# Re-layout of the softmax row maxima: split-maximum buffer, its transposes through PSUM, the copy to SBUF and the DMAs into the query rows

A Trainium2 kernel in raw Bass, reviewed for correctness before it was run.

## The reference

~~~python
import numpy as np
import jax
import jax.numpy as jnp
def _softmax(x, axis=-1):
    return jax.nn.softmax(x, axis=axis)
def _gelu(x):
    return jax.nn.gelu(x, approximate=True)
def _silu(x):
    return jax.nn.silu(x)
def _sigmoid(x):
    return jax.nn.sigmoid(x)
def _layernorm(x, axis=-1, eps=1e-05):
    m = jnp.mean(x, axis=axis, keepdims=True)
    v = jnp.var(x, axis=axis, keepdims=True)
    return (x - m) / jnp.sqrt(v + eps)
def _scatter_add(tgt, idx, src, axis=0):
    return tgt.at[idx].add(src)
def _segment_sum(src, seg, n):
    return jax.ops.segment_sum(src, seg, n)
kernel_name = 'mk_audio_tower_d1_tok_audfeat512_r4_606d0a'
def setup_inputs(seed: int=0):
    np.random.seed(seed)
    _w = jnp.asarray
    def _rec_inputs():
        import jax
        import jax.numpy as jnp
        _rk = jax.random.key(seed)
        x = -3.53888e-05 + 1.00021 * jax.random.normal(jax.random.fold_in(_rk, 1), (16, 750, 23), jnp.float32)
        return x
    x = _rec_inputs()
    def _L0_tok_setup():
        import jax, jax.numpy as jnp
        import numpy as np
        CONTEXT = 5
        DILATION = 1
        BN_EPS = 1e-05
        def _tdnn_forward(x, W, b, gamma, beta):
            B, T, D = x.shape
            L = T - (CONTEXT - 1) * DILATION
            frames = jnp.stack([jax.lax.dynamic_slice_in_dim(x, k * DILATION, L, axis=1) for k in range(CONTEXT)], axis=2)
            patches = frames.reshape(B, L, CONTEXT * D)
            y = jnp.einsum('blf,of->blo', patches, W) + b
            y = jax.nn.relu(y)
            mean = jnp.mean(y, axis=(0, 1))
            var = jnp.var(y, axis=(0, 1))
            y = (y - mean) * jax.lax.rsqrt(var + BN_EPS) * gamma + beta
            return y
        key = jax.random.key(seed)
        k1, k2, k3 = jax.random.split(key, 3)
        B, T, D, O = (64, 1024, 23, 128)
        x = jax.random.normal(k1, (B, T, D), dtype=jnp.float32)
        fan_in = D * CONTEXT
        bound = 1.0 / np.sqrt(fan_in)
        W = jax.random.uniform(k2, (O, fan_in), dtype=jnp.float32, minval=-bound, maxval=bound)
        b = jax.random.uniform(k3, (O,), dtype=jnp.float32, minval=-bound, maxval=bound)
        gamma = jnp.ones((O,), dtype=jnp.float32)
        beta = jnp.zeros((O,), dtype=jnp.float32)
        return {'x': x, 'W': W, 'b': b, 'gamma': gamma, 'beta': beta}
    _L0_tok_all = _L0_tok_setup()
    _L0_tok_in = {k: v for k, v in _L0_tok_all.items() if k in ('W', 'b', 'gamma', 'beta')}
    del _L0_tok_all
    def _L0_attn_setup():
        import jax, jax.numpy as jnp
        import numpy as np
        N_HEAD = 8
        def _split_heads(x, n_head):
            b, s, c = x.shape
            return x.reshape(b, s, n_head, c // n_head).transpose(0, 2, 1, 3)
        key = jax.random.key(seed)
        ks = jax.random.split(key, 5)
        D = 128
        q = jax.random.normal(ks[0], (2, 1024, D), dtype=jnp.float32)
        s = 0.02
        Wq = jax.random.normal(ks[1], (D, D), dtype=jnp.float32) * s
        Wk = jax.random.normal(ks[2], (D, D), dtype=jnp.float32) * s
        Wv = jax.random.normal(ks[3], (D, D), dtype=jnp.float32) * s
        Wo = jax.random.normal(ks[4], (D, D), dtype=jnp.float32) * s
        z = jnp.zeros((D,), dtype=jnp.float32)
        return {'q': q, 'Wq': Wq, 'bq': z, 'Wk': Wk, 'bk': z, 'Wv': Wv, 'bv': z, 'Wo': Wo, 'bo': z}
    _L0_attn_all = _L0_attn_setup()
    _L0_attn_in = {k: v for k, v in _L0_attn_all.items() if k in ('Wq', 'bq', 'Wk', 'bk', 'Wv', 'bv', 'Wo', 'bo')}
    del _L0_attn_all
    def _L0_ffn_setup():
        import jax, jax.numpy as jnp
        import numpy as np
        B, S, D = (8, 1024, 128)
        H = 512
        O = 128
        E = 8
        TOP_K = 1
        key = jax.random.key(seed)
        ks = jax.random.split(key, 8)
        sc = 0.02
        return {'x': jax.random.normal(ks[0], (B, S, D), dtype=jnp.float32), 'Wr': jax.random.normal(ks[1], (D, E), dtype=jnp.float32) * sc, 'br': jnp.zeros((E,), dtype=jnp.float32), 'W1': jax.random.normal(ks[2], (E, D, H), dtype=jnp.float32) * sc, 'b1': jnp.zeros((E, H), dtype=jnp.float32), 'W2': jax.random.normal(ks[3], (E, H, O), dtype=jnp.float32) * sc, 'b2': jnp.zeros((E, O), dtype=jnp.float32)}
    _L0_ffn_all = _L0_ffn_setup()
    _L0_ffn_in = {k: v for k, v in _L0_ffn_all.items() if k in ('Wr', 'br', 'W1', 'b1', 'W2', 'b2')}
    del _L0_ffn_all
    return {'x': x, 'L0_tok_W': _L0_tok_in['W'], 'L0_tok_b': _L0_tok_in['b'], 'L0_tok_gamma': _L0_tok_in['gamma'], 'L0_tok_beta': _L0_tok_in['beta'], 'L0_attn_Wq': _L0_attn_in['Wq'], 'L0_attn_bq': _L0_attn_in['bq'], 'L0_attn_Wk': _L0_attn_in['Wk'], 'L0_attn_bk': _L0_attn_in['bk'], 'L0_attn_Wv': _L0_attn_in['Wv'], 'L0_attn_bv': _L0_attn_in['bv'], 'L0_attn_Wo': _L0_attn_in['Wo'], 'L0_attn_bo': _L0_attn_in['bo'], 'L0_ffn_Wr': _L0_ffn_in['Wr'], 'L0_ffn_br': _L0_ffn_in['br'], 'L0_ffn_W1': _L0_ffn_in['W1'], 'L0_ffn_b1': _L0_ffn_in['b1'], 'L0_ffn_W2': _L0_ffn_in['W2'], 'L0_ffn_b2': _L0_ffn_in['b2']}
def reference(x, L0_tok_W, L0_tok_b, L0_tok_gamma, L0_tok_beta, L0_attn_Wq, L0_attn_bq, L0_attn_Wk, L0_attn_bk, L0_attn_Wv, L0_attn_bv, L0_attn_Wo, L0_attn_bo, L0_ffn_Wr, L0_ffn_br, L0_ffn_W1, L0_ffn_b1, L0_ffn_W2, L0_ffn_b2):
    import jax
    import jax.numpy as jnp
    def _L0_tok_ref(x, W, b, gamma, beta):
        import jax, jax.numpy as jnp
        import numpy as np
        CONTEXT = 5
        DILATION = 1
        BN_EPS = 1e-05
        def _tdnn_forward(x, W, b, gamma, beta):
            B, T, D = x.shape
            L = T - (CONTEXT - 1) * DILATION
            frames = jnp.stack([jax.lax.dynamic_slice_in_dim(x, k * DILATION, L, axis=1) for k in range(CONTEXT)], axis=2)
            patches = frames.reshape(B, L, CONTEXT * D)
            y = jnp.einsum('blf,of->blo', patches, W) + b
            y = jax.nn.relu(y)
            mean = jnp.mean(y, axis=(0, 1))
            var = jnp.var(y, axis=(0, 1))
            y = (y - mean) * jax.lax.rsqrt(var + BN_EPS) * gamma + beta
            return y
        return _tdnn_forward(x, W, b, gamma, beta)
    def _L0_attn_ref(q, Wq, bq, Wk, bk, Wv, bv, Wo, bo):
        import jax, jax.numpy as jnp
        import numpy as np
        N_HEAD = 8
        def _split_heads(x, n_head):
            b, s, c = x.shape
            return x.reshape(b, s, n_head, c // n_head).transpose(0, 2, 1, 3)
        qp = _split_heads(q @ Wq.T + bq, N_HEAD)
        kp = _split_heads(q @ Wk.T + bk, N_HEAD)
        vp = _split_heads(q @ Wv.T + bv, N_HEAD)
        dh = qp.shape[-1]
        scale = 1.0 / jnp.sqrt(jnp.asarray(dh, dtype=qp.dtype))
        scores = jnp.einsum('bhqd,bhkd->bhqk', qp, kp) * scale
        probs = jax.nn.softmax(scores, axis=-1)
        attn = jnp.einsum('bhqk,bhkd->bhqd', probs, vp)
        b, h, s, _ = attn.shape
        merged = attn.transpose(0, 2, 1, 3).reshape(b, s, h * dh)
        return merged @ Wo.T + bo
    def _L0_ffn_ref(x, Wr, br, W1, b1, W2, b2):
        import jax, jax.numpy as jnp
        import numpy as np
        B, S, D = (8, 1024, 128)
        H = 512
        O = 128
        E = 8
        TOP_K = 1
        b, s, d = x.shape
        xf = x.reshape(-1, d)
        router_logits = xf @ Wr + br
        topk_logits, topk_idx = jax.lax.top_k(router_logits, TOP_K)
        topk_gates = jax.nn.softmax(topk_logits, axis=1)
        out = jnp.zeros((xf.shape[0], O), dtype=x.dtype)
        for k in range(TOP_K):
            idx_k = topk_idx[:, k]
            gate_k = topk_gates[:, k:k + 1]
            for e in range(E):
                h = jax.nn.relu(xf @ W1[e] + b1[e])
                oe = h @ W2[e] + b2[e]
                mask = (idx_k == e)[:, None]
                out = out + jnp.where(mask, gate_k * oe, 0.0)
        return out.reshape(b, s, O)
    h = _L0_tok_ref(x, L0_tok_W, L0_tok_b, L0_tok_gamma, L0_tok_beta)
    h = h + _L0_attn_ref(_layernorm(h, axis=-1), L0_attn_Wq, L0_attn_bq, L0_attn_Wk, L0_attn_bk, L0_attn_Wv, L0_attn_bv, L0_attn_Wo, L0_attn_bo)
    h = h + _L0_ffn_ref(_layernorm(h, axis=-1), L0_ffn_Wr, L0_ffn_br, L0_ffn_W1, L0_ffn_b1, L0_ffn_W2, L0_ffn_b2)
    return h
_drawn_inputs = setup_inputs
def setup_inputs(seed=0):
    import zlib
    import numpy as np
    out = dict(_drawn_inputs(seed))
    spreads = {'L0_tok_gamma': (1.0, 0.2),
     'L0_tok_beta': (0.0, 0.1),
     'L0_attn_bq': (0.0, 0.8),
     'L0_attn_bk': (0.0, 0.8),
     'L0_attn_bv': (0.0, 0.342),
     'L0_attn_bo': (0.0, 0.1),
     'L0_ffn_br': (0.0, 0.1),
     'L0_ffn_b1': (0.0, 0.285),
     'L0_ffn_b2': (0.0, 0.1)}
    factors = {'L0_attn_Wq': 8.0, 'L0_attn_Wk': 8.0, 'L0_attn_Wv': 6.776}
    for name, (base, spread) in spreads.items():
        noise = np.random.default_rng([zlib.crc32(name.encode()), seed]).standard_normal(out[name].shape)
        drawn = base * np.exp(spread * noise) if base else spread * noise
        out[name] = jnp.asarray(drawn.astype(out[name].dtype))
    for name, factor in factors.items():
        out[name] = (out[name] * factor).astype(out[name].dtype)
    return out
~~~

## The kernel before

This version passed the check below.

Parts that the change does not touch are left out, as marked.

~~~python
import concourse.bass as bass
from concourse import mybir
from contextlib import ExitStack
def audio_tower(
    nc: bass.Bass,
    x_t: bass.AP,
    tok_w: bass.AP,
    tok_b: bass.AP,
    gamma: bass.AP,
    beta: bass.AP,
    wq: bass.AP,
    bq: bass.AP,
    wk: bass.AP,
    bk: bass.AP,
    wv: bass.AP,
    bv: bass.AP,
    wo: bass.AP,
    bo: bass.AP,
    wr: bass.AP,
    br: bass.AP,
    w1: bass.AP,
    b1: bass.AP,
# ... lines 23 to 25 left out
):
# ... lines 27 to 29 left out
    ALU = mybir.AluOpType
    ACT = mybir.ActivationFunctionType
    AX = mybir.AxisListType
    FEAT, B, T = x_t.shape
    TAPS, D = tok_w.shape
    CONTEXT = TAPS // FEAT
    L = T - CONTEXT + 1
    HALF = L // 2
    H = 8
    DH = D // H
    NT = -(-L // D)
    LP = NT * D
    LAST = L - (NT - 1) * D
    GH = 4
    QUAD = 32
    E, _, HID = w1.shape
    JH = HID // D
    EPS = 1e-5
    SCALE = DH ** -0.5
    NTOK = B * L
    CAP = (-(-NTOK // D) + 1) * D
    DEAD = E * CAP
    SLOTS = (NTOK + E * (D - 1)) // D
    ROUND = 6
    EARLY = ((B - 1) * L - E * (D - 1)) // D // ROUND * ROUND
    assert SLOTS <= 128
    FAR = 1 << 20
    ROW = 2 * D + 4
    ID, GATE = 2 * D, 2 * D + 1
    Q_PARTS = (0, 0, 1, 1, 0, 2)
    K_PARTS = (0, 1, 0, 1, 2, 0)
    KR = len(Q_PARTS) * DH
    KM = KR + 2
    WIDE_Q = 512
    NARROW_Q = L - WIDE_Q
    WIDE_STEPS = NT * GH
    HALF_STEPS = WIDE_STEPS + NT * GH // 2
    STEPS = 2 * HALF_STEPS
    HALF_GROUPS = 2 * NT
    GROUPS = 2 * HALF_GROUPS
    LEAD = 48
    WEIGH_AT = (7, 11, 15, 19, 24, 27, 31, 32, 34, 35, 37, 39)
    OUT_AT = (28, 40)
    LN1_AT = (13, 15, 16, 18, 20, 21)
    LN2_AT = (29, 32, 33, 35, 36, 37)
    GATE_AT, H_AT = 55, (14, 20)
    T_AT, INV_AT, MULT_AT, BACK_AT, REST_AT = (38, 41, 1, 5), (54, 6), (63, 8), (9, 12), (17, 24)
    ROUTE_AT = (42, 43, 44, 45, 46, 48)
    RANK_AT = (57, 58, 60, 68, 71)
    LOAD1_AT = (20, 22, 24, 26, 29, 30, 35, 36, 38, 39, 41, 42)
    LOAD0_AT = (69, 71, 73, 75, 77, 78, 80, 82, 83, 86, 87, 89)
    SCATTER_AT = (0, 2, 4, 6, 9, 11)
    N_ST, N_MX, N_P = 3, 3, 3
    WIDE = 16
    CHUNKS = ((0, 1), (1, 3), (3, 6), (6, 9), (9, 12), (12, B))
    SPAN = B * T - (CONTEXT - 1)
    q_dram = nc.dram_tensor("q_parts_dram", (D, 3, L), bf16).ap()
    k_dram = nc.dram_tensor("k_parts_dram", (D, 3, L), bf16).ap()
    rows_dram = nc.dram_tensor("routed_rows_dram", (DEAD + D, ROW), fp32).ap()
    out_rows = out.rearrange("b t d -> (b t) d")
    ctx = ExitStack()
    with ctx:
        def sb(name, shape, dt=fp32):
            return ctx.enter_context(nc.sbuf_tensor(name, shape, dt))
        def sem(name):
            return ctx.enter_context(nc.semaphore(name))
        seq = sb("seq", [128, B * LP])
        RING, QW = N_P * GH * WIDE_Q, H * LP // 2
        arena = sb("arena", [128, RING + 2 * QW + 2 * LP])
        patches = arena[0:TAPS, 0:SPAN]
        p_ring = arena[:, 0:RING]
        probs = p_ring.rearrange("p (n j t) -> p n j t", n=N_P, j=GH)
        narrow_probs = p_ring.rearrange("p (n t) -> p n t", n=NT)
        q_rows = [arena[0:KM, RING + QW * n:RING + QW * (n + 1)].bitcast(bf16).rearrange("p (h t) -> p h t", h=H)
                  for n in range(2)]
        xn = arena[:, RING + 2 * QW:RING + 2 * QW + LP].rearrange("p (t d) -> p t d", t=NT)
        merged = arena[:, RING + 2 * QW + LP:RING + 2 * QW + 2 * LP]
        k_rows = [sb(f"k_rows{n}", [KM, H, L], bf16) for n in range(2)]
        values = [sb(f"values{n}", [128, NT, H, 32]) for n in range(3)]
        q_full, k_full = sb("q_full", [128, L]), sb("k_full", [128, L])
        q_rest, k_rest = sb("q_rest", [128, L]), sb("k_rest", [128, L])
        q_part, k_part = sb("q_part", [128, 3, L], bf16), sb("k_part", [128, 3, L], bf16)
        h_t = sb("h_t", [128, LP])
        h_cur = sb("h_cur", [128, NT, D])
        xn_t = sb("xn_t", [128, LP])
        o_un = sb("o_un", [128, 2, LP])
        wo_t, bv_all, bo_t = (o_un[:, 0, D * n:D * (n + 1)] for n in range(3))
        merged_t = sb("merged_t", [128, LP])
        rows = sb("rows", [128, NT, ROW])
        half_max = sb("half_max", [128, H // 2 * NT, 4])
        neg_max = sb("neg_max", [128, H * NT])
        max_parts = sb("max_parts", [128, 2, NT, 2, GH], bf16)
        max_rows = [sb(f"max_rows{g}", [2 * GH, L], bf16) for g in range(2)]
        stats = sb("stats", [128, NT, 6])
        mv = sb("mv", [128, NT, 2])
        var_eps = sb("var_eps", [128, NT])
        m_diff, m_both, m_ss, m_half, m_mean, m_var = (sb(f"m_{n}", [128, NT]) for n in ("diff", "both", "ss", "half", "mean", "var"))
        n_diff, n_both, n_ss, n_half, n_mean, n_var = (sb(f"n_{n}", [128, NT]) for n in ("diff", "both", "ss", "half", "mean", "var"))
        rstd = sb("rstd", [128, NT])
        stats2 = sb("stats2", [128, NT, 6])
        mv2 = mv
        var_eps2 = sb("var_eps2", [128, NT])
        rstd2 = sb("rstd2", [128, NT])
        by_tok = sb("by_tok", [128, 2, LP])
        tok_w_sb, mean_w, bo_bc = by_tok[0:TAPS, 0, 0:D], by_tok[:, 0, D:2 * D], by_tok[:, 0, 2 * D:3 * D]
        bn_stats = by_tok[:, 1, 0:2 * B * 6].rearrange("p (n k) -> p n k", k=6)
        r_den = sb("r_den", [128, 2, LP // QUAD])
        logits = sb("logits", [128, NT, E])
        top = sb("top", [128, NT])
        scored = sb("scored", [128, NT, E])
        scored2 = sb("scored2", [128, NT, E])
        best = sb("best", [128, NT])
        picked = sb("picked", [128, NT, E])
        onehot = sb("onehot", [128, NT + 1, E], bf16)
# ... lines 144 to 172 left out
        W_ALL = B1 + JH
        w_sb = seq[:, 0:E * W_ALL].rearrange("p (e n) -> p e n", e=E)
        W_LAST = -(-E * W_ALL // LP)
# ... lines 176 to 198 left out
        N_W = len(slot_w)
        FRONT_BANKS, TAIL_BANKS = (0, 1, 2, 3, 4, 5, 6, 7), (7, 0, 1, 2, 3, 4, 5)
        psum = ctx.enter_context(nc.psum_tensor("psum", [128, 8, 512], fp32))
# ... lines 202 to 268 left out
        FIRST_LOOP = 1
        FILLS = (("HTOK", 0, 5), ("HTOK", 1, 9), ("PROJ", 0, 12), ("PROJ", 1, 21), ("MAX1", 0, 29), ("XNT", 0, 35),
                 ("XNT", 1, 38), ("Q", 0, 40), ("Q", 1, 45), ("K", 0, 48), ("K", 1, 52), ("V", 0, 56),
                 ("RANK", 0, 58), ("MAX0", 0, 64), ("V", 1, 71))
        EMPTY_AT = {("HTOK", 0): 5, ("HTOK", 1): 9, ("MAX1", 0): 29, ("XNT", 0): 35, ("XNT", 1): 38,
                    ("Q", 0): (42, 43), ("Q", 1): (45, 46), ("K", 0): (49, 50), ("K", 1): (53, 54), ("V", 0): 56,
                    ("MAX0", 0): 65, ("V", 1): 71}
        STAGE = {"V": 2, "MAX1": 0, "HTOK": 2, "XNT": 2, "PROJ": -1, "Q": 2, "MAX0": 1, "K": 2, "RANK": -1}
# ... lines 277 to 297 left out
        def bank_free(engine, i, task, part):
            ahead = {FIRST_BODY: len(FRONT_BANKS), LAST_BODY: len(TAIL_BANKS)}.get(i, 1)
            wait(engine, s_free, max(fill(i, task, part) - ahead, fills_before(i)))
        def in_turn(engine, i, task, part):
            if is_body(i, FIRST_BODY) or is_body(i, LAST_BODY):
                wait(engine, s_free, fill(i, task, part) - 1)
        def scores(i, s):
            return i * STEPS + (s + 1)
# ... lines 306 to 323 left out
        ROUTES, RANKS, MERGED = 6, 4, 4
        TABLES, EARLIES = 12, 10
        TURNS = 10
# ... lines 327 to 334 left out
        FIRST_BODY, LAST_BODY = -2, B
# ... lines 336 to 342 left out
        def split(engine, ops, counts, i, name):
            full, rest, part, k = {"Q": (q_full, q_rest, q_part, 0), "K": (k_full, k_rest, k_part, 3)}[name]
            done = (i + 2) * 6 + k
            engine.wait_ge(s_free, fill(i, name, 1))
            ops.tensor_tensor(rest[:, :], full[:, :], part[:, 0, :], ALU.subtract).then_inc(s_split, 1)
            wait_apart(engine, s_split, done + 1, counts)
            ops.tensor_scalar(part[:, 1, :], rest[:, :], 1.0, None, ALU.mult).then_inc(s_split, 1)
# ... lines 350 to 372 left out
        def weighed_before(i, g, wide, kt):
# ... lines 374 to 376 left out
            return first + kt - 2 if kt >= N_P else first - NT + 2 * kt + 2
        def load_patches(engine, c, low, high):
            t0, t1 = CHUNKS[c][0] * T, min(CHUNKS[c][1] * T, SPAN)
            taps = bass.AP(x_t.tensor, x_t.offset + low * B * T + t0, [[B * T, high - low], [1, CONTEXT], [1, t1 - t0]])
            engine.dma_start(patches[CONTEXT * low:CONTEXT * high, t0:t1], taps)\
                  .then_inc((s_frames if low == 0 else s_rest)[c], 16)
        def load_tok_w(engine, low, high):
            engine.dma_start(tok_w_sb[CONTEXT * low:CONTEXT * high, :],
                             tok_w.rearrange("(k f) d -> f k d", f=FEAT)[low:high, :, :]).then_inc(s_tokw, 16)
        nc.disable_value_cache = True
        block = ctx.enter_context(nc.Block())
        @block.sync
        def _(sp):
# ... lines 390 to 398 left out
            for j in range(GH):
                sp.dma_start(wo_wr[QUAD * j:QUAD * (j + 1), 0:D],
                             wo.rearrange("(g j c) d -> j g c d", g=2, j=GH)[j, :, :, :]).then_inc(s_const, 16)
                sp.dma_start(bv_sb[QUAD * j:QUAD * (j + 1), :],
                             bv.rearrange("(g j c) -> j g c", g=2, j=GH)[j, :, :].unsqueeze(2)).then_inc(s_const, 16)
            sp.wait_ge(s_pool_c, 2)
            sp.dma_start(rows_dram[DEAD:DEAD + D, :], pad_row[:, :]).then_inc(s_pad, 16)
            def load_parts(par, g, name, wanted, i, steps):
                dst, src, parts = {"Q": (q_rows, q_dram, Q_PARTS), "K": (k_rows, k_dram, K_PARTS)}[name]
                for n, part in enumerate(parts):
                    if part in wanted:
                        step = next(steps)
                        if 0 <= i + step // STEPS < B:
                            sp.wait_ge(s_st, scores(i, step))
                        sp.dma_start(dst[par][DH * n:DH * (n + 1), GH * g:GH * (g + 1), 0:L],
                                     src[64 * g:64 * (g + 1), part, :].rearrange("(h j) t -> j h t", j=DH))\
                          .then_inc(s_ld[g], 16)
            def store_q(i, parts):
                for part in parts:
                    if part == 0:
                        sp.wait_ge(s_free, fill(i, "Q", 1))
                    else:
                        sp.wait_ge(s_split, (i + 2) * 6 + part + 1)
                    sp.dma_start(q_dram[:, part, :], q_part[:, part, :]).then_inc(s_q_w, 16)
            def store_k(i, part):
                if part == 0:
                    sp.wait_ge(s_free, fill(i, "K", 1))
                else:
                    sp.wait_ge(s_split, (i + 2) * 6 + part + 4)
                sp.dma_start(k_dram[:, part, :], k_part[:, part, :]).then_inc(s_k_w[part], 16)
            def load_first_heads(i, par):
                sp.wait_ge(s_q_w, (i + 2) * 48 + 48)
                steps = iter(LOAD0_AT)
                load_parts(par, 0, "Q", (0, 1, 2), i, steps)
                for part in range(3):
                    if is_body(i, FIRST_BODY) and part > 0:
                        store_k(i, part)
                for part in range(3):
                    sp.wait_ge(s_k_w[part], (i + 2) * 16 + 16)
                    load_parts(par, 0, "K", (part,), i, steps)
            def body(i, par):
                if live(i, 1):
                    wait(sp, s_st, i * STEPS if live(i, -1) else 0)
                    load_parts(1 - par, 1, "Q", (0, 1, 2), i, iter(LOAD1_AT))
                if live(i, 0):
                    sp.wait_ge(s_free, fill(i, "MAX1", 0))
                    for n in range(2):
                        sp.dma_start(q_rows[par][KR + n:KR + n + 1, GH:H, 0:L],
                                     max_rows[1][GH * n:GH * (n + 1), :]).then_inc(s_mrow, 16)
                if live(i, 1):
                    load_parts(1 - par, 1, "K", (0, 1, 2), i, iter(LOAD1_AT[6:]))
                if isinstance(i, int) and i == W_LAST + 2:
                    sp.wait_ge(s_ln2, W_LAST + 1)
                    sp.dma_start(w_sb[:, :, W1:W1 + HID], w1.rearrange("e p n -> p e n")).then_inc(s_w, 16)
                    for e in range(E):
                        sp.dma_start(w_sb[:, e, W2:W2 + HID].rearrange("p (j n) -> p j n", j=JH),
                                     w2[e].rearrange("(j p) n -> p j n", p=128)).then_inc(s_w, 16)
                    sp.dma_start(w_sb[:, :, B2:B2 + D], b2.partition_broadcast(128)).then_inc(s_w, 16)
                    sp.dma_start(w_sb[:, :, B1:B1 + JH], b1).then_inc(s_w, 16)
                if live(i, 2):
                    wait(sp, s_ld[1], (i + 2) * 192)
                    store_q(i, range(3 if is_body(i, FIRST_BODY) else 1))
                    store_k(i, 0)
                if live(i, 1):
                    sp.wait_ge(s_free, fill(i, "MAX0", 0))
                    for n in range(2):
                        sp.dma_start(q_rows[1 - par][KR + n:KR + n + 1, 0:GH, 0:L],
                                     max_rows[0][GH * n:GH * (n + 1), :]).then_inc(s_mrow, 16)
                if live(i, 2):
                    if not is_body(i, FIRST_BODY):
                        store_q(i, (1, 2))
                        store_k(i, 1)
                        store_k(i, 2)
                    if live(i, 0):
                        sp.wait_ge(s_st, scores(i, HALF_STEPS - 1))
                    load_first_heads(i, par)
            run_bodies(sp, body)
            def load_slot(s, n, r):
                if not isinstance(r, int) or r > 0:
                    sp.wait_ge(s_fy, s - (ROUND - 1))
                first = sp.value_load(slot_r_i[0:1, bass.ds(s, 1)], min_val=0, max_val=DEAD)
                sp.dma_start(slot_rows[n][:, :], rows_dram[bass.ds(first, D), :]).then_inc(s_in[n], 16)
            sp.wait_ge(s_pv, B * GROUPS)
            sp.wait_ge(s_early_tab, 1)
            sp.wait_ge(s_scat, (B - 1) * NT * 16)
            for s in range(2 * ROUND):
                load_slot(s, s % ROUND, s // ROUND)
            pad_regions(sp, range(E))
            sp.wait_ge(s_scat, B * NT * 16)
# ... lines 488 to 500 left out
        def _(pool):
            for c in range(len(CHUNKS)):
                load_patches(pool, c, WIDE, FEAT)
            nc.gpsimd.memset(ident[:, :], 0.0)
            nc.gpsimd.memset(identb[:, :], 0.0)
            nc.gpsimd.memset(before[:, :], 1.0)
            nc.gpsimd.memset(valid[:, :, :], 1.0)
# ... lines 508 to 544 left out
            def merge(st, parts, out_var, counter, done):
# ... lines 546 to 557 left out
                pool.wait_ge(counter, done + 4)
            def body(i, par):
                if live(i, -2):
                    scatter(i, i - 2)
                if live(i, 2):
# ... lines 563 to 574 left out
                    if is_body(i, FIRST_BODY):
                        pool.wait_ge(s_cv, 2)
                    pool.wait_ge(s_free, fill(i, "HTOK", 1))
                    nc.gpsimd.tensor_tensor(h_wr[:, b % 4, :, :], h_wr[:, b % 4, :, :],
                                            row_c[:, :].unsqueeze(1).to_broadcast([128, NT, E]), ALU.add)
# ... lines 580 to 630 left out
        def _(act):
# ... lines 632 to 637 left out
                nc.scalar.activation(seq[:, b * LP + half * HALF:b * LP + (half + 1) * HALF],
                                     psum[:, n % 8, 0:HALF], ACT.Relu, bias=tok_b_sb[:, 0:1]).then_inc(s_tok_y, 1)
            act.wait_ge(s_tok_st, 2 * B + 5)
            act.wait_ge(s_vec_c, 1)
            def normed(b, k):
                last = nc.scalar.activation(h_t[:, HALF * k:HALF * (k + 1)], seq[:, bass.ds(b * LP + HALF * k, HALF)],
                                            ACT.Identity, bias=bn_shift[:, 0:1], scale=bn_scale[:, 0:1])
                if k == 1:
                    last.then_inc(s_ht, 1)
            normed(0, 0)
            normed(0, 1)
            def copy_out(i, name, part, dst):
                act.wait_ge(s_misc, fill(i, name, part))
                in_turn(act, i, name, part)
                if name == "HTOK":
                    nc.scalar.copy(h_wr[:, (i + 2) % 4, 3 * part:3 * (part + 1), :].rearrange("p t e -> p (t e)"),
                                   bank(i, name, part)[:, 3 * D:3 * D + 3 * E])
                nc.scalar.copy(dst, bank(i, name, part)[:, 0:3 * D]).then_inc(s_free, 1)
            def max_out(i, b, g, name):
                act.wait_ge(s_misc, fill(i, name, 0))
                wait(act, s_mrow, (b - 1) * 64 + 32 * (g + 1) if not isinstance(b, int) or b > 0 else 0)
                nc.scalar.copy(max_rows[g][:, :], misc_b[0:2 * GH, 0:L]).then_inc(s_free, 1)
            def q_or_k(i, name, half, k):
                full, part, bias, scale = {"Q": (q_full, q_part, bq4, SCALE), "K": (k_full, k_part, bk_sb, 1.0)}[name]
                dst = (full[:, :] if k == 0 else part[:, 0, :])[:, HALF * half:HALF * (half + 1)]
                if k == 0:
                    act.wait_ge(s_misc, fill(i, name, half))
                    in_turn(act, i, name, half)
                    if name == "Q":
                        wait(act, s_q_w, (i + 2) * 48)
                    else:
                        for n in range(3):
                            wait(act, s_k_w[n], (i + 2) * 16)
                last = nc.scalar.activation(dst, bank(i, name, half)[:, 0:HALF], ACT.Identity, bias=bias[:, 0:1], scale=scale)
                if k == 1:
                    last.then_inc(s_free, 1)
            def values_out(i, k):
                act.wait_ge(s_misc, fill(i, "V", k))
                in_turn(act, i, "V", k)
                nc.scalar.copy(values[(i + 2) % 3][:, 3 * k:3 * (k + 1), :, 0:DH],
                               bank(i, "V", k)[:, 0:3 * D].rearrange("p (t h d) -> p t h d", t=3, h=H)).then_inc(s_free, 1)
            def constants():
                act.wait_ge(s_cp, 2)
                nc.scalar.copy(wo_t, st_bank[0][:, 0:D]).then_inc(s_ca, 1)
                act.wait_ge(s_cp, 3)
                nc.scalar.copy(wo_wr[:, D:D + E], st_bank[2][:, 0:E])
                nc.scalar.copy(bo_t, mx_bank[0][:, 0:D]).then_inc(s_ca, 1)
            def body(i, par):
                if is_body(i, FIRST_BODY + 1):
                    constants()
                for s in range(STEPS):
# ... lines 689 to 700 left out
                    for p, at in ((0, OUT_AT[0]), (1, OUT_AT[1]), (2, HALF_STEPS + OUT_AT[0]), (3, OUT_AT[1] - HALF_STEPS)):
                        b, ahead = (i, 0) if p < 3 else (i - 1, -1)
                        if s == at and live(i, ahead):
# ... lines 704 to 706 left out
                            first, n = ((0, WIDE_Q), (WIDE_Q, NARROW_Q))[p % 2]
                            nc.scalar.copy(o_un[:, p // 2, first:first + n], o_bank[:, 0:n]).then_inc(s_o, 1)
                    if s == EMPTY_AT["MAX1", 0] and live(i, 0):
                        max_out(i, i, 1, "MAX1")
# ... lines 711 to 740 left out
            def xt_evac(s, n):
                act.wait_ge(s_fx, s + 1)
                if not isinstance(s, int) or s >= 2:
                    act.wait_ge(s_f1, s - 1)
                nc.scalar.copy(slot_xt[n % 2][:, :], psum[:, n % 2, 0:D]).then_inc(s_fxt, 1)
            def act_turn(s, n, r):
                if not isinstance(s, int) or s + 1 < SLOTS:
# ... lines 748 to 752 left out
        def _(dve):
# ... lines 754 to 780 left out
            for n in range(2):
                nc.vector.memset(q_rows[n][0:KR, :, L:LP], 0.0)
            dve.wait_ge(s_cp, 1)
            nc.vector.tensor_tensor(wr_c[:, :], wr_sb[:, :], psum[:, 0, 0:E], ALU.subtract).then_inc(s_cw, 1)
            nc.vector.tensor_copy(bv_all, bv_sb[:, 0:1].to_broadcast([128, D])).then_inc(s_cw, 1)
            dve.wait_ge(s_bn_pow, 1)
            nc.vector.tensor_tensor(bn_scale[:, :], bn_rstd[:, :], gamma_sb[:, :], ALU.mult).then_inc(s_tok_st, 1)
            dve.wait_ge(s_tok_st, 2 * B + 3)
            nc.vector.tensor_tensor(bn_ms[:, :], bn_mv[:, 0:1], bn_scale[:, :], ALU.mult).then_inc(s_tok_st, 1)
            dve.wait_ge(s_tok_st, 2 * B + 4)
            nc.vector.tensor_tensor(bn_shift[:, :], beta_sb[:, :], bn_ms[:, :], ALU.subtract).then_inc(s_tok_st, 1)
            dve.wait_ge(s_pool_c, 2)
            def layer_stats(k, tiles_of, st, counter):
                op = nc.vector.bn_stats(st[:, k, :], tiles_of[:, k, 0:D])
                if k == NT - 1:
                    op.then_inc(counter, 1)
            def layer_moments(st, mean_var, out_var, counter, done):
                wait_apart(dve, counter, done + 1, s_apart_v)
                for t in range(NT):
                    last = nc.vector.bn_aggr(mean_var[:, t, :], st[:, t, :])
                last.then_inc(counter, 1)
                dve.wait_ge(counter, done + 2)
                nc.vector.tensor_scalar(out_var[:, :], mean_var[:, :, 1], EPS, None, ALU.add).then_inc(counter, 1)
            def maxima(b, g, n):
                k = 3 * g
                n_g = GH * NT
                full = neg_max[:, n_g * g:n_g * (g + 1)].rearrange("p (u t a) -> p t u a", u=2, a=2)
                high, low = (max_parts[:, g, :, part, :].rearrange("p t (u a) -> p t u a", a=2) for part in range(2))
                if n == 0:
                    dve.wait_ge(s_red, b * STEPS + HALF_STEPS * (g + 1))
                    nc.vector.tensor_reduce(neg_max[:, n_g * g:n_g * (g + 1)].rearrange("p (n a) -> p n a", a=2),
                                            half_max[:, n_g // 2 * g:n_g // 2 * (g + 1), :].rearrange("p n (c a) -> p n a c", c=2),
                                            AX.X, ALU.max, negate=True).then_inc(s_max, 1)
                elif n == 1:
                    dve.wait_ge(s_max, b * 6 + (k + 1))
                    nc.vector.tensor_copy(high, full).then_inc(s_max, 1)
                else:
                    dve.wait_ge(s_max, b * 6 + (k + 2))
                    nc.vector.tensor_tensor(low, full, high, ALU.subtract).then_inc(s_max, 1)
            def turn(r, g, k):
                first = LP // 2 * k
                dve.wait_ge(s_o, r * 4 + 2 * g + 1 + k)
                nc.vector.transpose(by_tok[:, g, first:first + LP // 2], o_un[:, g, first:first + LP // 2])\
                  .then_inc(s_turn, 1)
            def inverse(r, g):
                dve.wait_ge(s_turn, r * TURNS + 4 * g + 2)
                nc.vector.reciprocal(r_den[:, g, :], by_tok[:, g, :].rearrange("p (n c) -> p n c", c=QUAD)[:, :, DH])\
                  .then_inc(s_turn, 1)
            def normalise(r, g):
                dve.wait_ge(s_turn, r * TURNS + 4 * g + 3)
                nc.vector.tensor_tensor(
                    merged.rearrange("p (n c) -> p n c", c=QUAD)[:, :, DH * g:DH * (g + 1)],
                    by_tok[:, g, :].rearrange("p (n c) -> p n c", c=QUAD)[:, :, 0:DH],
                    r_den[:, g, :].unsqueeze(2).to_broadcast([128, LP // QUAD, DH]), ALU.mult).then_inc(s_turn, 1)
            def turn_back(r, k):
                dve.wait_ge(s_turn, r * TURNS + 8)
# ... lines 837 to 843 left out
            def residual(i, r, k):
# ... lines 845 to 852 left out
                nc.vector.tensor_tensor(
                    rows[:, 3 * k:3 * (k + 1), 0:D], both[:, :, 0:D],
                    seq[:, bass.ds(r * LP + 3 * D * k, 3 * D)].rearrange("p (t d) -> p t d", t=3), ALU.add)\
                    .then_inc(s_free, 1)
            def per(a):
                return a[:, :].unsqueeze(2).to_broadcast([128, NT, E])
# ... lines 859 to 881 left out
            def ranks(i, r, k):
# ... lines 883 to 889 left out
                elif k == 1:
                    dve.wait_ge(s_rk, r * RANKS + 1)
                    nc.vector.tensor_tensor(next_row[:, :], bank(i, "RANK", 0)[:, NT * E:(NT + 1) * E], next_row[:, :],
                                            ALU.add)\
                      .then_inc(s_free, 1)
                elif k == 2:
                    nc.vector.tensor_tensor(place1[:, :, :], place[:, :, :], picked[:, :, :], ALU.mult)\
# ... lines 897 to 903 left out
            def early_table():
# ... lines 905 to 910 left out
                dve.wait_ge(s_early, 3)
                nc.vector.tensor_copy(full[:, :], full_i[:, :]).then_inc(s_early, 1)
                dve.wait_ge(s_early, 4)
                nc.vector.tensor_tensor_scan(full_cum[:, :], full[:, :], zero_e[:, :], 0.0, ALU.add, ALU.add)
# ... lines 915 to 945 left out
            def weights(e, n):
                nc.vector.tensor_copy(slot_w[n % N_W].unsqueeze(1), w_sb[:, bass.ds(e, 1), :]).then_inc(s_fw, 1)
            def body(i, par):
                if is_body(i, FIRST_BODY + 1):
                    constants()
                if is_body(i, LAST_BODY):
                    early_table()
                for s in range(STEPS):
# ... lines 954 to 981 left out
                    if s in LN1_AT and live(i, 2):
                        if s == LN1_AT[0]:
                            dve.wait_ge(s_free, fill(i, "HTOK", 1))
                            wait(dve, s_ln_p, ln_p_done(i + 2))
                        layer_stats(LN1_AT.index(s), h_cur, stats, s_ln)
# ... lines 987 to 993 left out
                    if s in LN2_AT and live(i, -1):
                        if s == LN2_AT[0]:
                            dve.wait_ge(s_free, fill(i, "PROJ", 1))
                            wait(dve, s_ln2_p, ln2_p_done(i - 1))
                        layer_stats(LN2_AT.index(s), rows, stats2, s_ln2)
# ... lines 999 to 1062 left out
            run_slots(dve, N_W, dve_turn, late_table)
        @block.tensor
        def _(pe):
            pe.wait_ge(s_tokw, 16 * 2)
            for n in range(2 * B):
# ... lines 1068 to 1072 left out
                if n >= 8:
                    pe.wait_ge(s_tok_y, n - 7)
                nc.tensor.matmul(psum[:, n % 8, 0:HALF], tok_w_sb[:, :],
                                 patches[:, b * T + half * HALF:b * T + (half + 1) * HALF],
                                 start=True, stop=True).then_inc(s_tok, 1)
# ... lines 1078 to 1081 left out
            pe.wait_ge(s_cw, 1)
            nc.tensor.matmul(psum[:, 0, 0:E], mean_w[:, :], wr_sb[:, :], start=True, stop=True).then_inc(s_cp, 1)
            pe.wait_ge(s_cw, 3)
            def quad(dst, weights, moving, start=True, stop=True):
                for n in range(0, dst.shape[0], QUAD):
                    m = min(QUAD, dst.shape[0] - n)
                    last = nc.tensor.matmul(dst[n:n + m], weights[:, n:n + m], moving, start=start, stop=stop)
                return last
            def transposes(to, part, src):
                for n in range(3):
                    last = nc.tensor.transpose(to[:, D * n:D * (n + 1)], src(3 * part + n), ident[:, :])
                return last
            def task(i, par, name, part):
                bank_free(pe, i, name, part)
                to = bank(i, name, part)
                if name == "V":
                    for n in range(3):
                        t = 3 * part + n
                        last = quad(to[:, D * n:D * (n + 1)], xn_t[:, D * t:D * (t + 1)], wv_sb[:, :])
                elif name in ("MAX0", "MAX1"):
                    g = int(name[3])
                    pe.wait_ge(s_max, (i + (1 - g)) * 6 + 3 * (g + 1))
                    for t in range(NT):
                        last = nc.tensor.transpose(misc_b[0:2 * GH, D * t:D * (t + 1)],
                                                   max_parts[:, g, t, :, :].rearrange("p a h -> p (a h)"), identb[:, :])
                elif name == "HTOK":
                    pe.wait_ge(s_ht, (i + 2) + 1)
                    last = transposes(to, part, lambda t: h_t[:, D * t:D * (t + 1)])
                    for n in range(3):
                        t = 3 * part + n
                        last = quad(to[:, 3 * D + E * n:3 * D + E * (n + 1)], h_t[:, D * t:D * (t + 1)], wr_c[:, :])
                elif name == "XNT":
                    pe.wait_ge(s_ln_p, ln_p_done(i + 3) - 1)
                    last = transposes(to, part, lambda t: xn[:, t, :])
                elif name == "PROJ":
                    pe.wait_ge(s_turn, (i - 1) * TURNS + 9 + part)
                    for n in range(3):
                        t = 3 * part + n
                        last = quad(to[:, (D + E) * n:(D + E) * (n + 1)], merged_t[:, D * t:D * (t + 1)], wo_wr[:, :])
                elif name in ("Q", "K"):
                    if name == "Q" and part == 0:
                        pe.wait_ge(s_free, fill(i, "XNT", 1))
                    for first, n in ((0, HALF // 2), (HALF // 2, HALF - HALF // 2)):
                        last = quad(to[:, first:first + n], (wq_sb if name == "Q" else wk_sb)[:, :],
                                    xn_t[:, part * HALF + first:part * HALF + first + n])
                else:
# ... lines 1128 to 1134 left out
            def weigh(b, G):
# ... lines 1136 to 1138 left out
                if kt == 0:
                    wait(pe, s_o, b * 4 + G // NT)
                for j in range(GH):
                    if wide:
                        moving = probs[0:kn(kt), kt % N_P, j, :]
                    else:
                        moving = narrow_probs[0:kn(kt), kt, NARROW_Q * j:NARROW_Q * (j + 1)]
                    last = nc.tensor.matmul(o_bank[32 * j:32 * (j + 1), 0:WIDE_Q if wide else NARROW_Q],
                                            values[b % 3][0:kn(kt), kt, GH * g + j, :], moving,
                                            start=kt == 0, stop=kt == NT - 1, skip_group_check=True)
                last.then_inc(s_pv, 1)
            def constants():
                nc.tensor.transpose(st_bank[0][:, 0:D], wo_wr[:, 0:D], ident[:, :])
                nc.tensor.matmul(st_bank[1][:, 0:D], bv_all, wo_wr[:, 0:D], start=True, stop=True).then_inc(s_cp, 1)
                pe.wait_ge(s_ca, 1)
                pe.wait_ge(s_cv, 1)
                nc.tensor.matmul(st_bank[2][:, 0:E], wo_t, wr_c[:, :], start=True, stop=True)
                nc.tensor.transpose(mx_bank[0][:, 0:D], bo_all[:, :], ident[:, :]).then_inc(s_cp, 1)
                pe.wait_ge(s_ca, 2)
                nc.tensor.matmul(mx_bank[1][:, 0:E], bo_t, wr_c[:, :], start=True, stop=True).then_inc(s_cp, 1)
            def body(i, par):
                if is_body(i, FIRST_BODY + 1):
                    pe.wait_ge(s_free, fills_before(i))
                    constants()
                if is_body(i, LAST_BODY):
                    pe.wait_ge(s_exp, B * STEPS)
                    pe.wait_ge(s_red, B * STEPS)
                for s in range(STEPS):
                    if live(i, 0):
                        g, wide, kt, j = step_of(s)
                        h = GH * g + j
                        if s % HALF_STEPS == 0:
                            pe.wait_ge(s_mrow, i * 64 + 32 * (g + 1))
                        wait(pe, s_exp, scores(i, s) - N_ST)
                        if wide:
                            quad(st_bank[s % N_ST][0:kn(kt), 0:WIDE_Q], k_rows[par][0:KM, h, D * kt:D * kt + kn(kt)],
                                 q_rows[par][0:KM, h, 0:WIDE_Q]).then_inc(s_st, 1)
                        else:
                            for n in range(2):
# ... lines 1178 to 1181 left out
                    if 0 <= b < B:
# ... lines 1183 to 1186 left out
                        if n < 2:
                            quad(mx_bank[m % N_MX][:, 0:WIDE_Q], q_rows[b % 2][0:KR, 2 * u + n, D * t:D * (t + 1)],
                                 k_rows[b % 2][0:KR, 2 * u + n, 0:WIDE_Q]).then_inc(s_mx, 1)
                        else:
                            for a in range(2):
# ... lines 1192 to 1200 left out
                    if is_body(i, LAST_BODY) and s == WEIGH_AT[-1] - HALF_STEPS + 1:
                        pe.wait_ge(s_early, EARLIES)
                        nc.tensor.transpose(tab_bank[0:1, 0:D], early_e[:, :], ident[:, :])
                        nc.tensor.transpose(tab_bank[0:1, D:2 * D], early_r[:, :], ident[:, :]).then_inc(s_early_t, 1)
                    for name, part, at in FILLS:
                        if s == at and live(i, STAGE[name]):
                            task(i, par, name, part)
            run_bodies(pe, body)
            pe.wait_ge(s_free, fill(LAST_BODY, "RANK", 0))
            def late_rows(r):
                if r == 1:
                    pe.wait_ge(s_tab, TABLES - 1)
                    nc.tensor.transpose(tab_bank[0:1, 0:D], slot_e[:, :], ident[:, :])
                    nc.tensor.transpose(tab_bank[0:1, D:2 * D], slot_r[:, :], ident[:, :]).then_inc(s_tab_t, 1)
            def x_t_slot(s, n, r):
                pe.wait_ge(s_in[n], r * 16 + 16)
                if not isinstance(s, int) or s >= 2:
                    pe.wait_ge(s_fxt, s - 1)
                nc.tensor.transpose(psum[:, n % 2, 0:D], slot_rows[n][:, D:2 * D], ident[:, :]).then_inc(s_fx, 1)
            def layer1(s, n):
                pe.wait_ge(s_fw, s + 1)
# ... lines 1222 to 1248 left out
def kernel(**inputs):
# ... lines 1250 to 1266 left out
    args = [nc.dram_tensor(n, v.shape, mybir.dt.from_np(v.dtype), kind="ExternalInput").ap()
# ... lines 1268 to 1270 left out
    args.append(nc.dram_tensor("out_dram", shape, mybir.dt.float32, kind="ExternalOutput").ap())
# ... lines 1272 to 1274 left out
~~~

## The change

The negated row maxima, split into a high and a low bf16 part, go from token-on-partition layout into two extra contraction rows of `q_rows`. Storing `max_parts` as (part, head, tile) makes each part of one head group a single [128, 24] block, so two transposes replace six and the ScalarE copy shrinks from 746 columns to 128. The two parts land at partitions 0 and 32 of the misc bank, one copy moves both to `max_rows`, and each DMA then streams 24 rows of 128 into one contiguous 4 x 768 run of `q_rows`.

~~~diff
--- before.py
+++ after.py
@@ -117,10 +117,10 @@
         merged_t = sb("merged_t", [128, LP])
         rows = sb("rows", [128, NT, ROW])
         half_max = sb("half_max", [128, H // 2 * NT, 4])
         neg_max = sb("neg_max", [128, H * NT])
-        max_parts = sb("max_parts", [128, 2, NT, 2, GH], bf16)
-        max_rows = [sb(f"max_rows{g}", [2 * GH, L], bf16) for g in range(2)]
+        max_parts = sb("max_parts", [128, 2, 2, GH, NT], bf16)
+        max_rows = [sb(f"max_rows{g}", [QUAD + GH * NT, D], bf16) for g in range(2)]
         stats = sb("stats", [128, NT, 6])
         mv = sb("mv", [128, NT, 2])
         var_eps = sb("var_eps", [128, NT])
         m_diff, m_both, m_ss, m_half, m_mean, m_var = (sb(f"m_{n}", [128, NT]) for n in ("diff", "both", "ss", "half", "mean", "var"))
@@ -442,10 +442,10 @@
                     load_parts(1 - par, 1, "Q", (0, 1, 2), i, iter(LOAD1_AT))
                 if live(i, 0):
                     sp.wait_ge(s_free, fill(i, "MAX1", 0))
                     for n in range(2):
-                        sp.dma_start(q_rows[par][KR + n:KR + n + 1, GH:H, 0:L],
-                                     max_rows[1][GH * n:GH * (n + 1), :]).then_inc(s_mrow, 16)
+                        sp.dma_start(q_rows[par][KR + n:KR + n + 1, GH:H, :],
+                                     max_rows[1][QUAD * n:QUAD * n + GH * NT, :]).then_inc(s_mrow, 16)
                 if live(i, 1):
                     load_parts(1 - par, 1, "K", (0, 1, 2), i, iter(LOAD1_AT[6:]))
                 if isinstance(i, int) and i == W_LAST + 2:
                     sp.wait_ge(s_ln2, W_LAST + 1)
@@ -461,10 +461,10 @@
                     store_k(i, 0)
                 if live(i, 1):
                     sp.wait_ge(s_free, fill(i, "MAX0", 0))
                     for n in range(2):
-                        sp.dma_start(q_rows[1 - par][KR + n:KR + n + 1, 0:GH, 0:L],
-                                     max_rows[0][GH * n:GH * (n + 1), :]).then_inc(s_mrow, 16)
+                        sp.dma_start(q_rows[1 - par][KR + n:KR + n + 1, 0:GH, :],
+                                     max_rows[0][QUAD * n:QUAD * n + GH * NT, :]).then_inc(s_mrow, 16)
                 if live(i, 2):
                     if not is_body(i, FIRST_BODY):
                         store_q(i, (1, 2))
                         store_k(i, 1)
@@ -655,9 +655,9 @@
                 nc.scalar.copy(dst, bank(i, name, part)[:, 0:3 * D]).then_inc(s_free, 1)
             def max_out(i, b, g, name):
                 act.wait_ge(s_misc, fill(i, name, 0))
                 wait(act, s_mrow, (b - 1) * 64 + 32 * (g + 1) if not isinstance(b, int) or b > 0 else 0)
-                nc.scalar.copy(max_rows[g][:, :], misc_b[0:2 * GH, 0:L]).then_inc(s_free, 1)
+                nc.scalar.copy(max_rows[g][:, :], misc_b[0:QUAD + GH * NT, 0:D]).then_inc(s_free, 1)
             def q_or_k(i, name, half, k):
                 full, part, bias, scale = {"Q": (q_full, q_part, bq4, SCALE), "K": (k_full, k_part, bk_sb, 1.0)}[name]
                 dst = (full[:, :] if k == 0 else part[:, 0, :])[:, HALF * half:HALF * (half + 1)]
                 if k == 0:
@@ -803,10 +803,10 @@
                 nc.vector.tensor_scalar(out_var[:, :], mean_var[:, :, 1], EPS, None, ALU.add).then_inc(counter, 1)
             def maxima(b, g, n):
                 k = 3 * g
                 n_g = GH * NT
-                full = neg_max[:, n_g * g:n_g * (g + 1)].rearrange("p (u t a) -> p t u a", u=2, a=2)
-                high, low = (max_parts[:, g, :, part, :].rearrange("p t (u a) -> p t u a", a=2) for part in range(2))
+                full = neg_max[:, n_g * g:n_g * (g + 1)].rearrange("p (u t a) -> p u a t", u=2, a=2)
+                high, low = (max_parts[:, g, part, :, :].rearrange("p (u a) t -> p u a t", a=2) for part in range(2))
                 if n == 0:
                     dve.wait_ge(s_red, b * STEPS + HALF_STEPS * (g + 1))
                     nc.vector.tensor_reduce(neg_max[:, n_g * g:n_g * (g + 1)].rearrange("p (n a) -> p n a", a=2),
                                             half_max[:, n_g // 2 * g:n_g // 2 * (g + 1), :].rearrange("p n (c a) -> p n a c", c=2),
@@ -1100,11 +1100,11 @@
                         last = quad(to[:, D * n:D * (n + 1)], xn_t[:, D * t:D * (t + 1)], wv_sb[:, :])
                 elif name in ("MAX0", "MAX1"):
                     g = int(name[3])
                     pe.wait_ge(s_max, (i + (1 - g)) * 6 + 3 * (g + 1))
-                    for t in range(NT):
-                        last = nc.tensor.transpose(misc_b[0:2 * GH, D * t:D * (t + 1)],
-                                                   max_parts[:, g, t, :, :].rearrange("p a h -> p (a h)"), identb[:, :])
+                    for n in range(2):
+                        last = nc.tensor.transpose(misc_b[QUAD * n:QUAD * n + GH * NT, 0:D],
+                                                   max_parts[:, g, n, :, :].rearrange("p h t -> p (h t)"), identb[:, :])
                 elif name == "HTOK":
                     pe.wait_ge(s_ht, (i + 2) + 1)
                     last = transposes(to, part, lambda t: h_t[:, D * t:D * (t + 1)])
                     for n in range(3):
~~~

## The check

The check is the build for the chip, then a run in the instruction-level simulator with its race detector on. The run must end, and the outputs must be finite and agree with the reference within bounds. The ways it can end:

A. it passes
B. a data race: two accesses to the same memory (SBUF, PSUM or DRAM) that nothing orders, a PSUM bank conflict among them
C. a semaphore race: a wait that different increments can meet, or an increment or clear that is not ordered with a wait and can change what the wait sees
D. deadlock or hang: instructions wait on each other for ever, whether the build finds the cycle, the simulator stops, or the run times out
E. NaN or inf turns up in an output or on the way
F. wrong values: finite, but they differ from the reference by more than the check allows
G. a read of memory that was never written or still holds another tile's data, or an access out of bounds
H. the build refuses the kernel: no space, an operand or instruction that the hardware rules do not allow, or a check of the builder such as low-precision accumulation
I. the chip stops the program with an error

## The review, before the run

Sizes: L = 746, NT = 6, LP = 768, GH = 4, D = 128, KR = 96, so `GH * NT` = 24 and `QUAD + GH * NT` = 56.

**Index mapping.** `neg_max` within a group is indexed u·12 + t·2 + a. `full` becomes (u, a, t) with strides 12, 1, 2, and `high`/`low` have strides 12, 6, 1, so element (u, a, t) lands at head 2u+a, tile t, as before. The transpose puts it on partition 32n + 6h + t. The DMA source order (h, t, d) equals the destination order h, then 128t + d, because 24·128 = 4·768. Safe.

**DMA shapes.** The destination is [1, 4, 768] and the source [24, 128]. Existing DMAs already pair unequal shapes of equal size, such as `wo_wr[QUAD * j:QUAD * (j + 1), 0:D]` against a [2, 16, 128] source. Low risk.

**Extra destination columns.** The DMAs now also write columns 746..767 of partitions 96 and 97. The pad memset covers `q_rows[n][0:KR, ...]`, and the maxima matmuls read `0:KR`, so neither touches those partitions. The wide score matmul shown stops at column 512; the narrow one is left out, but NARROW_Q = L − 512 ends it at L. The pad values are maxima over zeroed queries and are finite.

**Semaphores.** There are still two DMAs per group, 16 each on `s_mrow`, so 64 per row. PE waits for `i * 64 + 32 * (g + 1)`, and `max_out` waits for the same total one row earlier before it overwrites `max_rows[g]`. `s_max` still counts three steps per group, and `s_free` still rises once per copy. No new wait can cycle.

**PSUM order.** PE waits through `bank_free`, both transposes run in order, ACT waits on `s_misc`, and the next task waits on `s_free`. No collision or race appears.

**Operand rules.** An output at partition 32 with 24 columns matches the quadrant placement that `quad` already uses. A 56-partition ACT copy starts at partition 0. `max_rows` gets smaller.

**Least trusted place.** This is `nc.scalar.copy(max_rows[g][:, :], misc_b[0:QUAD + GH * NT, 0:D])`. The two transposes write partitions 0..23 and 32..55, but the copy reads 0..55. No line of this task writes partitions 24..31. The old copy read exactly the eight partitions that its transposes had filled.

The bytes there are not unwritten. Every bank was filled by the token matmuls, and later misc tasks write all 128 partitions. They are fp32 leftovers, though, now decoded as bf16.

- For MAX1 at i = 0, the previous occupant is HTOK part 1. For i ≥ 1 it is PROJ part 1.
- For MAX0 it is V part 0 while V is live, partly covered by RANK once that is live.

128 bf16 columns are 64 fp32 words. The low half of each word is a run of arbitrary mantissa bits, and one 16-bit pattern in 256 has an all-ones bf16 exponent. Eight partitions times 64 low halves gives 512 candidates, or about two NaN or infinite values per MAX1 copy. A given copy escapes with a chance near 13%, and all sixteen escaping is negligible. The first MAX0, over V, is equally exposed.

These values go into `max_rows` partitions 24..31. The DMAs read only 0..23 and 32..55, so the result is not damaged. By dataflow alone the outputs stay right.

The outcome therefore depends on whether the simulator objects to a non-finite value in an instruction's operand or result along the way. Nothing in the code closes this: there is no memset of the gap, no zero padding of the transposed block to 32 columns, and no split into two copies. Elsewhere the kernel keeps pads finite and limits reads to written partitions, as with `0:kn(kt)` and the zeroed `L:LP` query columns.

**Numerics.** The high and low parts have the same values as before, so wrong finite values are unlikely.

Chances: A 0.40, B 0.02, C 0.01, D 0.01, E 0.46, F 0.02, G 0.05, H 0.02, I 0.01.

Forecast: E.

## The result

The version produced NaN or inf.

~~~text
NonfiniteError: psum has 1 nan elements, 0.013950892857142856%
~~~

## The repair

A later version passed the same check. Against the failing version:

~~~diff
--- before.py
+++ after.py
@@ -650,19 +650,21 @@
                 act.wait_ge(s_misc, fill(i, name, part))
                 in_turn(act, i, name, part)
                 if name == "HTOK":
                     nc.scalar.copy(h_wr[:, (i + 2) % 4, 3 * part:3 * (part + 1), :].rearrange("p t e -> p (t e)"),
                                    bank(i, name, part)[:, 3 * D:3 * D + 3 * E])
                 nc.scalar.copy(dst, bank(i, name, part)[:, 0:3 * D]).then_inc(s_free, 1)
             def max_out(i, b, g, name):
                 act.wait_ge(s_misc, fill(i, name, 0))
                 wait(act, s_mrow, (b - 1) * 64 + 32 * (g + 1) if not isinstance(b, int) or b > 0 else 0)
-                nc.scalar.copy(max_rows[g][:, :], misc_b[0:QUAD + GH * NT, 0:D]).then_inc(s_free, 1)
+                for n in range(2):
+                    last = nc.scalar.copy(max_rows[g][QUAD * n:QUAD * n + GH * NT, :], misc_b[QUAD * n:QUAD * n + GH * NT, 0:D])
+                last.then_inc(s_free, 1)
             def q_or_k(i, name, half, k):
                 full, part, bias, scale = {"Q": (q_full, q_part, bq4, SCALE), "K": (k_full, k_part, bk_sb, 1.0)}[name]
                 dst = (full[:, :] if k == 0 else part[:, 0, :])[:, HALF * half:HALF * (half + 1)]
                 if k == 0:
                     act.wait_ge(s_misc, fill(i, name, half))
                     in_turn(act, i, name, half)
                     if name == "Q":
                         wait(act, s_q_w, (i + 2) * 48)
                     else:
~~~

## Why

**The fault.** The changed `max_out` reads more partitions of the misc bank than its task writes. The two transposes go to `misc_b[QUAD * n:QUAD * n + GH * NT, 0:D]`. With `QUAD` = 32 and `GH * NT` = 24 they fill partitions 0..23 and 32..55. The copy then reads `misc_b[0:QUAD + GH * NT, 0:D]`, which is partitions 0..55. Nothing in the task writes partitions 24..31.

**What lies in the gap.** Outside the first and last bodies the misc tasks share one bank, so those eight partitions hold what an earlier task left. In body −1, `MAX0` (step 64) follows V part 0 (step 56), whose matmuls wrote fp32 results over all 128 partitions. In body 0, `MAX1` (step 29) follows HTOK part 1.

The transposes take bf16 input, and the Trainium skill's page on PSUM says a transpose writes its input dtype uncast. The copy therefore decodes the leftovers as bf16, and its 128 columns cover 64 fp32 words per partition. The low half of each word is mantissa bits. About one 16-bit pattern in 256 has an all-ones bf16 exponent, so, if those bits are spread evenly, 8 × 64 = 512 halves give about two non-finite values per copy.

**The message.** It reports 1 NaN element and 0.013950892857142856 %. One element at that share means 7168 elements, and 56 × 128 = 7168. That is exactly the PSUM operand of the changed copy. The old operand, 8 × 746 = 5968 elements, would give another share. Never-written memory is filled with NaN, and a never-written gap would hold far more than one NaN element, so a single NaN points to stale data.

**The repair.** The loop `for n in range(2):` with the slice `QUAD * n:QUAD * n + GH * NT` makes two copies. Each reads exactly the 24 partitions that one transpose wrote, so the gap is never an operand. This cures the read of leftovers and does not merely hide it.

The repaired version still reads partitions 0..23 and 32..55 and passes. That places the NaN in 24..31.

`last.then_inc(s_free, 1)` keeps one increment per task, now on the second ScalarE copy, so the waits on `s_free` keep their counts. `max_rows` partitions 24..31 are no longer written by `max_out`, and both DMAs skip them through `max_rows[g]` slices of 24 rows. The price is one more ScalarE instruction per task.

The rest of the change stays as it was and is not at fault: the order of `max_parts`, the rearranges in `maxima`, the two transposes, and the DMAs that write all 768 columns.

**Not settled.** The message names neither the instruction nor the trip. In code order the first such copy is `MAX0` in body −1, but whether it was the one that stopped the run is not shown. The gap's contents are worked out from task order and the fills, not printed.

## On a chip

Only the checker objects, as far as the code shows: the copied leftovers land in `max_rows` partitions 24..31, which no DMA reads, so the outputs would not change. No skill page says that a NaN passing through a ScalarE copy stops a program, and no chip run is shown.

## The review in hindsight

The review chose E and named the right line. The deciding step was to set the partitions the transposes write (0..23 and 32..55) against those the copy reads (0..55). It then asked what the gap holds and of which dtype. Its estimate of "about two NaN or infinite values per MAX1 copy" fits the one NaN reported.

Its remaining doubt, "whether the simulator objects to a non-finite value in an instruction's operand or result", was about the checker and not about the kernel, and it kept A at 0.40.

One small weakness is the order. It led with MAX1 at i = 0, while `STAGE` gives MAX0 stage 1, so its first copy comes a body earlier, in body −1 over V part 0. The review named V part 0 as its occupant but put its risk only as "equally exposed". This did not affect the forecast.

## What to carry to other kernels

When several small transposes or matmuls are packed at quadrant starts and drained by one wide copy, compare the partitions written with the partitions read; blocks of fewer than 32 partitions leave gaps. A gap in a reused PSUM bank holds an earlier task's bits, and fp32 leftovers decoded as bf16 yield NaN at a rate that can be estimated. The simulator can stop on a NaN in an operand even if no later instruction uses it, so drain only what was written.
